# A change to a kernel

A Trainium2 kernel in raw Bass. Each change is traced through the code before it is run; then its result is given, and at the end why.

## The inputs

From the reference program:

~~~python
kernel_name = 'mk_decoder_preln_d1_seqx_r8_87e9a8'
~~~

The reference program's inputs, by name, type and shape:

~~~text
x: float32 [8, 128, 512]
ctx_4096: float32 [8, 128, 512]
L0_attn_Wqkv: float32 [512, 544]
L0_attn_Wo: float32 [512, 512]
L0_ffn_A_w: float32 [512, 512]
L0_ffn_B_w: float32 [512, 512]
L0_ffn_Wq_w: float32 [16, 512]
L0_ffn_keys: float32 [64, 16]
~~~

## The kernel

This version passes the check below. Parts that the changes do not touch are left out, as marked.

~~~python
from contextlib import ExitStack
import concourse.bass as bass
from concourse import mybir
F32 = mybir.dt.float32
F32R = mybir.dt.float32r
BF16 = mybir.dt.bfloat16
ALU = mybir.AluOpType
ACT = mybir.ActivationFunctionType
AX = mybir.AxisListType
NB, S, D = 8, 128, 512
NC = D // 128
HEADS, HD = 32, 16
HC = 128 // HD
EXPERTS, RANK, RDIM = 64, 8, 16
TAPS, TOPK = 9, 16
SCALING = 32.0 / TOPK
EPS = 1e-5
LOW = -3.0e38
# ... lines 19 to 28 stand in the diff
            return st.enter_context(nc.sbuf_tensor(name, shape, dt))
        def pb(name, dt=F32):
            return st.enter_context(nc.psum_tensor(name, [128, 512], dt))
# ... lines 32 to 49 stand in the diff
        maskt = sb("maskt", [128, 128], BF16)
        half_neg = sb("half_neg", [128, 1])
        stats1 = sb("stats1", [128, 6]); mv1 = sb("mv1", [128, 2]); ve1 = sb("ve1", [128, 1]); rstd1 = sb("rstd1", [128, 1])
# ... lines 53 to 94 stand in the diff
            stat3 mvr3 vadd3 rstdr3 hn_ready hT_ps hT_ready z_ps rq_ps rq_ready sc_ps sc_ready top_c esc_ready gate_step zg_ready zgT_ps zgT_ready
            ffn_ps c_done out_done""".split()
        s = {n: sem(n) for n in names}
        def freed(eng, name, value):
            if not isinstance(value, int) or value > 0:
                eng.wait_ge(s[name], value)
        def hold(eng, name, value):
            eng.wait_ge(s[name], value)
            if not isinstance(value, int):
                eng.sem_inc(s["held"], 1)
        block = st.enter_context(nc.Block())
        def turns(eng, body):
            body(0, None, None)
            body(1, 0, None)
            body(2, 1, 0)
            with eng.Fori(3, NB) as i:
                body(i, i - 1, i - 2)
            body(None, NB - 1, NB - 2)
            body(None, None, NB - 1)
        @block.sync
        def _(sp):
            sp.dma_start(x_all[:, 0, :], x[0]).then_inc(s["in_x0"], 16)
            sp.dma_start(mat[:, IDENT, :], mats[:, IDENT, :]).then_inc(s["in_ident"], 16)
            sp.dma_start(w_qkv[:, :, :], wqkv.rearrange("(k p) n -> p k n", p=128)).then_inc(s["in_wqkv"], 16)
            sp.dma_start(bmask[:, :], blockmask).then_inc(s["in_small"], 16)
            sp.dma_start(idb[:, :], identb).then_inc(s["in_small"], 16)
# ... lines 121 to 144 stand in the diff
            turns(sp, body)
            sp.wait_ge(s["out_done"], 16 * NB)
        @block.gpsimd
        def _(pool):
            pool.memset(half_neg[:, :], -0.5).then_inc(s["const_ready"], 1)
# ... lines 150 to 166 stand in the diff
            rstd(0, "mvr1", "vadd1", "rstdr1", mv1, ve1, rstd1)
            pool.wait_ge(s["in_wqkv"], 16)
            for j in range(HC):
                pool.tensor_copy(w_krep[:, :, j, :], w_qkv[:, :, HEADS * HD:HEADS * HD + HD]).then_inc(s["krep_ready"], 1)
            turns(pool, body)
        @block.scalar
        def _(act):
            def copy(dst, src):
                return act.activation(dst, src, ACT.Copy)
            def body(a, b, c):
                if a is not None:
                    act.wait_ge(s["xnT_ps"], a + 1)
                    freed(act, "kv_ps", a)
                    copy(xn_t[:, :, :], P[0][:, :]).then_inc(s["xnT_ready"], 1)
                if b is not None:
                    act.wait_ge(s["fctx_ps"], b * 4 + 1)
                    freed(act, "pe_ready", b)
                    copy(fv[:, :], P[5][:, :]).then_inc(s["fctx_ready"], 1)
                    act.wait_ge(s["fctx_ps"], b * 4 + 2)
# ... lines 186 to 198 stand in the diff
                    act.wait_ge(s["sc_ps"], c + 1)
                    copy(sc[:, :], P[6][:, 128:128 + EXPERTS]).then_inc(s["sc_ready"], 1)
                if b is not None:
                    freed(act, "po_ready", b)
                    act.wait_ge(s["fctx_ps"], b * 4 + 3)
                    copy(gv[:, :], P[5][:, :]).then_inc(s["fctx_ready"], 1)
# ... lines 205 to 207 left out
                if b is not None:
                    act.wait_ge(s["fctx_ps"], b * 4 + 4)
                    copy(gvx[:, :], P[5][:, :]).then_inc(s["fctx_ready"], 1)
                    act.wait_ge(s["corr_ps"], b + 1)
                    freed(act, "wtap_step", b * 3)
# ... lines 213 to 219 stand in the diff
                    for n in range(NC):
                        act.activation(ecorr[:, n, :], corr[:, n, :], ACT.Exp, bias=negtop[:, n:n + 1]).then_inc(s["ecorr_ready"], 1)
                for n, j in enumerate(JORDER):
                    if a is not None:
                        if n == 0:
                            freed(act, "pv_ps", a)
                        act.wait_ge(s["kl_ps"], a * 8 + n + 1)
                        act.activation(probs[:, j, :], P[n % 2][:, :], ACT.Exp).then_inc(s["exp_ready"], 1)
# ... lines 228 to 233 stand in the diff
            def moments(n, src, stats, mv, stat, mvr):
                dve.bn_stats(stats[:, :], src).then_inc(s[stat], 1)
                hold(dve, stat, n + 1)
                dve.bn_aggr(mv[:, :], stats[:, :]).then_inc(s[mvr], 1)
            def normalize(n, dst, src, mv, rs, rstdr, ready):
                dve.wait_ge(s[rstdr], n + 1)
# ... lines 240 to 246 stand in the diff
                dve.wait_ge(s["top_c"], c * 6 + 1)
                dve.tensor_scalar(negs[:, :], st8a[:, 0:1], -1.0, None, ALU.mult).then_inc(s["top_c"], 1)
                dve.match_replace(sc2[:, :], st8a[:, :], sc[:, :], LOW).then_inc(s["top_c"], 1)
                hold(dve, "top_c", c * 6 + 3)
                dve.max(st8b[:, :], sc2[:, :]).then_inc(s["top_c"], 1)
                hold(dve, "top_c", c * 6 + 4)
                dve.match_replace(sc3[:, :], st8b[:, :], sc2[:, :], LOW).then_inc(s["top_c"], 1)
                dve.wait_ge(s["top_c"], c * 6 + 5)
                dve.wait_ge(s["esc_ready"], c + 1)
                dve.scalar_tensor_tensor(out=gate[:, :], in0=sc3[:, :], scalar=PICKED, in1=esc[:, :], op0=ALU.is_lt,
                                         op1=ALU.mult).then_inc(s["top_c"], 1)
                dve.wait_ge(s["top_c"], c * 6 + 6)
                dve.tensor_reduce(gsum[:, :], gate[:, :], AX.X, ALU.add).then_inc(s["gate_step"], 1)
                dve.wait_ge(s["gate_step"], c * 3 + 1)
                dve.reciprocal(grec[:, :], gsum[:, :]).then_inc(s["gate_step"], 1)
                dve.wait_ge(s["gate_step"], c * 3 + 2)
                dve.tensor_scalar(gate2[:, :], gate[:, :], grec[:, :], SCALING, ALU.mult, ALU.mult).then_inc(s["gate_step"], 1)
                dve.wait_ge(s["gate_step"], c * 3 + 3)
                dve.wait_ge(s["z_ps"], c + 1)
                dve.tensor_tensor(zg[:, :].rearrange("p (e r) -> p e r", r=RANK), P[7][:, :].rearrange("p (e r) -> p e r", r=RANK),
                                  gate2[:, :].rearrange("p (e o) -> p e o", o=1).broadcast_to([128, EXPERTS, RANK]),
                                  ALU.mult).then_inc(s["zg_ready"], 1)
            def delays(b):
                hold(dve, "corr_ready", b + 1)
                for n in range(NC):
                    dve.max(top8[:, n, :], corr[:, n, :]).then_inc(s["top_a"], 1)
                dve.wait_ge(s["top_a"], b * 5 + 4)
                dve.tensor_scalar(negtop[:, :], top8[:, :, 0], -1.0, None, ALU.mult).then_inc(s["top_a"], 1)
                for n in range(NC):
                    dve.match_replace(corr2[:, n, :], top8[:, n, :], corr[:, n, :], LOW).then_inc(s["top_b"], 1)
                for n in range(NC):
                    hold(dve, "top_b", b * 13 + n + 1)
                    dve.max(next8[:, n, :], corr2[:, n, :]).then_inc(s["top_b"], 1)
                dve.wait_ge(s["top_b"], b * 13 + 8)
# ... lines 281 to 290 stand in the diff
                dve.wait_ge(s["wtap_step"], b * 3 + 2)
                dve.reciprocal(wrec[:, :], wsum[:, :]).then_inc(s["wtap_step"], 1)
                dve.wait_ge(s["wtap_step"], b * 3 + 3)
                dve.tensor_tensor(wtap[:, :, :], wtap[:, :, :], wrec[:, :].rearrange("p (n o) -> p n o", o=1).broadcast_to([128, NC, S]),
                                  ALU.mult).then_inc(s["wtap_ready"], 1)
            def body(a, b, c):
                if b is not None:
# ... lines 298 to 318 stand in the diff
                    hold(dve, "a_done", b + 1)
                    moments(b, x_all[:, b, :], stats2, mv2, "stat2", "mvr2")
                if a is not None:
                    row_max(a, 0)
# ... lines 323 to 333 stand in the diff
                    dve.tensor_scalar(nm_hi[:, :], P[2][0:HEADS, 0:S], -1.0, None, ALU.mult).then_inc(s["nmax_ready"], 1)
                    dve.wait_ge(s["nmax_ready"], a * 2 + 1)
                    dve.scalar_tensor_tensor(out=nm_lo[:, :], in0=P[2][0:HEADS, 0:S], scalar=-1.0, in1=nm_hi[:, :],
                                             op0=ALU.mult, op1=ALU.subtract).then_inc(s["nmax_ready"], 1)
                if b is not None:
                    dve.wait_ge(s["fq_ps"], b + 1)
# ... lines 340 to 347 stand in the diff
                    dve.wait_ge(s["xnT_ps"], a + 1)
                    normalize(a + 1, xn[:, :], x_all[:, a + 1, :], mv1, rstd1, "rstdr1", "xn_ready")
                if c is not None:
                    dve.wait_ge(s["ffn_ps"], c + 1)
# ... lines 352 to 359 stand in the diff
                    dve.tensor_tensor(po2[:, :], P[5][:, :], gvx[:, :], ALU.mult).then_inc(s["po_ready"], 1)
                    dve.wait_ge(s["inv_ps"], b + 1)
                    dve.tensor_tensor(x_all[:, b, :], x_all[:, b, :], P[4][:, :], ALU.add).then_inc(s["b_done"], 1)
                    hold(dve, "b_done", b + 1)
# ... lines 364 to 374 stand in the diff
        def _(pe):
            ident = mat[:, IDENT, :]
            def transposes(bank, src, signal):
# ... lines 378 to 393 stand in the diff
                ch, hf = n // 2, n % 2
                pe.matmul(P[n % 2][:, :], q_hi[:, ch, :], kb_hi[:, 4 * hf:4 * hf + 4, :], start=True, stop=False)
                pe.matmul(P[n % 2][:, :], idb[:, :], tab[:, ch, 4 * hf:4 * hf + 4, :], start=False, stop=True).then_inc(s["ql_ps"], 1)
# ... lines 397 to 412 stand in the diff
                    pe.wait_ge(s["xn_ready"], a + 1)
                    freed(pe, "exp_ready", a * 8)
# ... lines 415 to 425 stand in the diff
                    if first:
                        pe.wait_ge(s["in_wqkv"], 16)
                    pe.wait_ge(s["xnT_ready"], a + 1)
                    for n in range(NC):
                        for k in range(NC):
                            last = pe.matmul(P[1][:, n * S:(n + 1) * S], w_qkv[:, k, n * 128:(n + 1) * 128], xn_t[:, k, :],
                                             start=(k == 0), stop=(k == NC - 1))
                    last.then_inc(s["q_ps"], 1)
                    if first:
                        pe.wait_ge(s["krep_ready"], HC)
                    for k in range(NC):
                        pe.matmul(P[0][:, 0:S], w_krep[:, k, :, :], xn_t[:, k, :], start=(k == 0), stop=(k == NC - 1))
                    for k in range(NC):
                        last = pe.matmul(P[0][:, S:S + HD], xn_t[:, k, :], w_qkv[:, k, HEADS * HD + HD:], start=(k == 0), stop=(k == NC - 1))
                    last.then_inc(s["kv_ps"], 1)
# ... lines 441 to 453 stand in the diff
                if first:
                    pe.wait_ge(s["in_small"], 16 * 2)
                    pe.wait_ge(s["in_tab"], 16)
# ... lines 457 to 459 left out
                if c is not None:
                    pe.wait_ge(s["hT_ready"], c + 1)
                    for k in range(NC):
                        last = pe.matmul(P[6][0:RDIM, 0:S], w_rq[:, k, :], h_t[:, k, :], start=(k == 0), stop=(k == NC - 1))
                    last.then_inc(s["rq_ps"], 1)
                    freed(pe, "c_done", c)
                if a is not None:
# ... lines 467 to 473 stand in the diff
                            pe.wait_ge(s["rq_ready"], c + 1)
# ... lines 475 to 479 left out
                if b is not None:
                    context(b, GV, 2)
                    pe.wait_ge(s["qn_ready"], b + 1)
                    freed(pe, "b_done", b)
# ... lines 484 to 492 stand in the diff
                    for n in range(NC):
                        ch = slice(n * 128, (n + 1) * 128)
                        pe.matmul(P[4][:, ch], pr1[:, ch], mat[:, CR1, :], start=True, stop=False)
                        last = pe.matmul(P[4][:, ch], pr2[:, ch], mat[:, CR2, :], start=False, stop=True)
                    last.then_inc(s["corr_ps"], 1)
                if c is not None:
                    pe.wait_ge(s["zg_ready"], c + 1)
# ... lines 500 to 509 stand in the diff
                    if b is not None and n == WT_AT:
                        pe.wait_ge(s["wtap_ready"], b + 1)
                        transposes(4, wtap[:, :, :].rearrange("p n t -> p (n t)"), "wT_ps")
                    if b is not None and n == WT_AT + 1:
                        pe.wait_ge(s["wT_ready"], b + 1)
                        pe.matmul(P[4][:, :], mat[:, FWD, :], wtap_t[:, :], start=True, stop=True).then_inc(s["fw_ps"], 1)
                        pe.wait_ge(s["fctx_ready"], b * 4 + 4)
# ... lines 517 to 524 stand in the diff
                if a is not None:
                    if b is not None:
                        pe.wait_ge(s["a_done"], b + 1)
                    pe.wait_ge(s["nmax_ready"], a * 2 + 2)
                    for half in range(2):
                        pe.wait_ge(s["exp_ready"], a * 8 + 4 * half + 4)
                        for bank, lhs in ((2, vpad), (3, onesp)):
                            for j in JORDER[4 * half:4 * half + 4]:
                                g = 32 * (j // 2)
                                last = pe.matmul(P[bank][g:g + 32, :], lhs[:, j % 2, :], probs[:, j, :], start=(half == 0), stop=(half == 1))
                    last.then_inc(s["pv_ps"], 1)
            pe.wait_ge(s["in_ident"], 16)
            turns(pe, body)
def _constants():
# ... lines 539 to 548 left out
    fv = fwd.copy()
# ... lines 550 to 565 left out
    ei2 = np.concatenate([-se, se], 0)
    ei2[0] = 0.0
    ei2[hlf] = 0.0
    co, so = 2 * np.cos(wo_.T * tt) / L, 2 * np.sin(wo_.T * tt) / L
    oi1 = np.concatenate([co, co], 0)
    oi2 = np.concatenate([-so, so], 0)
    mats = np.stack([fwd, fv, swap, gv, gvx, gwd, cr1, cr2, ei1 / 2, ei2 / 2, oi1 / 2, oi2 / 2, np.eye(L)], 1).astype(np.float32)
    bf = mybir.dt.np(BF16)
    slopes = ((2.0 ** (-2.0 ** (-(np.log2(HEADS) - 3)))) ** np.arange(1, HEADS + 1)).astype(np.float32)
    pos = np.arange(S)
# ... lines 576 to 594 stand in the diff
    import concourse.bacc as bacc
    from concourse.bass_utils import run_bass_kernel_spmd
    nc = bacc.Bacc("TRN2", target_bir_lowering=False, num_devices=1)
    arrays = {
        "x": x, "ctx": ctx_4096, "wqkv": L0_attn_Wqkv, "wo": L0_attn_Wo, "a_t": np.asarray(L0_ffn_A_w).T,
        "b_t": np.asarray(L0_ffn_B_w).T, "wq_t": np.asarray(L0_ffn_Wq_w).T, "keys_t": np.asarray(L0_ffn_keys).T,
        **_constants(),
    }
    arrays = {f"in_{n}": np.ascontiguousarray(v) for n, v in arrays.items()}
    args = [nc.dram_tensor(n, v.shape, mybir.dt.from_np(v.dtype), kind="ExternalInput").ap() for n, v in arrays.items()]
# ... lines 605 to 608 left out
~~~

## The check

Each version is built for the chip and then run in the instruction-level simulator with its race detector on. The run must end, and the outputs must be finite and agree with the reference within bounds. A version can fail by a data race, a semaphore race, a deadlock, NaN or inf, wrong values, a read of memory that it has not written, or a refusal by the build. The simulator fills memory that was never written with NaN and refuses most reads of bytes that still belong to an earlier tile. The race detector takes semaphore waits and drains, with what follows from them, as order. Queue order serves between TensorE's matmuls and transposes, except in the row-tile case below; on another engine it does not order a compute instruction's write after an earlier compute instruction's read, whatever the distance. It also counts as data races, when nothing orders them, two engines on one PSUM bank and 32-partition quadrant, reads included; two matmuls from different row tiles of one tiling mode into one bank and quadrant; and two Pool instructions in which different Q7 cores both read or both write the same 16 partitions, the cores being counted from each operand's start partition. A wait on an engine's compute instruction covers its earlier compute instructions. Most reads of SBUF or PSUM bytes last written under another tensor's name are refused, padding included.

## Change 1, to the kernel above

~~~diff
--- before.py
+++ after.py
@@ -19,10 +19,13 @@
 PICKED = -1.0e38
 (FWD, FV, FVX, GV, GVX, GWD, CR1, CR2, EI1, EI2, OI1, OI2, IDENT) = range(13)
 NMATS = 13
-NCONST = 5
+NCONST = 4
 WT_AT = 4
+PAIRS = [(0, 0), (0, 1), (0, 2), (1, 0), (1, 1), (2, 0)]
+QROWS = len(PAIRS) * HD
+KROWS = QROWS + 5
 JORDER = [0, 2, 4, 6, 1, 3, 5, 7]
-def decoder_layer(nc, x, ctx_in, wqkv, wo, a_t, b_t, wq_t, keys_t, mats, table, rank_l, rank_r, blockmask, ones_pad, identb, causal, out):
+def decoder_layer(nc, x, ctx_in, wqkv, wo, a_t, b_t, wq_t, keys_t, mats, table, rank_l, rank_r, blockmask, parts, ones_pad, identb, causal, out):
     st = ExitStack()
     with st:
         def sb(name, shape, dt=F32):
@@ -32,18 +35,21 @@
         def sem(name):
             return st.enter_context(nc.semaphore(name))
         x_all = sb("x_all", [128, NB + 1, D])
-        ctx_all = sb("ctx_all", [128, NB, D])
+        ctx_raw = sb("ctx_raw", [128, D])
         mat = sb("mat", [128, NMATS, 128])
         w_qkv = sb("w_qkv", [128, NC, HEADS * HD + 2 * HD])
         w_krep = sb("w_krep", [128, NC, HC, HD])
-        w_o = sb("w_o", [128, NC, D])
-        w_a = sb("w_a", [128, NC, D])
-        w_b = sb("w_b", [128, NC, D])
+        stage = sb("stage", [128, NC, D])
+        w_o = [sb(f"w_o{h}", [128, NC, D], F32R) for h in range(2)]
+        w_a = [sb(f"w_a{h}", [128, NC, D], F32R) for h in range(2)]
+        w_b = [sb(f"w_b{h}", [128, NC, D], F32R) for h in range(2)]
+        mctx = [sb(f"mctx{h}", [128, 4, 128], F32R) for h in range(2)]
+        ctx_h = [sb(f"ctx_h{h}", [128, D], F32R) for h in range(2)]
         w_rq = sb("w_rq", [128, NC, RDIM])
         w_keys = sb("w_keys", [RDIM, EXPERTS])
         tab = sb("tab", [128, NC, HC, S], BF16)
         rank_lhs = sb("rank_lhs", [128, 128], BF16)
-        rank_rhs = sb("rank_rhs", [128, NC, HC, S], BF16)
+        part_mask = sb("part_mask", [128, 3])
         bmask = sb("bmask", [128, HC])
         onesp = sb("onesp", [128, 2, 32])
         idb = sb("idb", [128, 128], BF16)
@@ -53,42 +59,48 @@
         xn = sb("xn", [128, D])
         xn_t = sb("xn_t", [128, NC, S])
         q_hi = sb("q_hi", [128, NC, S], F32R)
-        q_lo = sb("q_lo", [128, NC, S], F32R)
+        q_part = [sb(f"q_part{n}", [128, NC * S], BF16) for n in range(3)]
+        q_rest = sb("q_rest", [128, NC * S])
         k_hi = sb("k_hi", [128, S], F32R)
-        k_lo = sb("k_lo", [128, S])
+        k_f = sb("k_f", [128, S])
+        k_part = [sb(f"k_part{n}", [128, S], BF16) for n in range(3)]
+        k_rest = sb("k_rest", [128, S])
+        k_stack = [sb(f"k_stack{n}", [128, S], BF16) for n in range(3)]
         kb_hi = sb("kb_hi", [128, HC, S], F32R)
-        kb_lo = sb("kb_lo", [128, HC, S], F32R)
+        q_stack = sb("q_stack", [KROWS, HC, NC, S], BF16)
         vpad = sb("vpad", [128, 2, 32])
-        rowmax = sb("rowmax", [128, HEADS])
+        rowmax = sb("rowmax", [128, HC, NC])
         nm_hi = sb("nm_hi", [HEADS, S], BF16)
         nm_lo = sb("nm_lo", [HEADS, S], BF16)
         probs = sb("probs", [128, HC, NC * S])
         rsum = sb("rsum", [128, D])
-        attn_t = sb("attn_t", [128, D])
+        attn_h = [sb(f"attn_h{h}", [128, D], F32R) for h in range(2)]
         stats2 = sb("stats2", [128, 6]); mv2 = sb("mv2", [128, 2]); ve2 = sb("ve2", [128, 1]); rstd2 = sb("rstd2", [128, 1])
         qn = sb("qn", [128, D])
         fv = sb("fv", [128, D]); fvx = sb("fvx", [128, D]); gv = sb("gv", [128, D]); gvx = sb("gvx", [128, D])
         pr1 = sb("pr1", [128, D]); pr2 = sb("pr2", [128, D])
-        corr = sb("corr", [128, NC, S]); corr2 = sb("corr2", [128, NC, S]); corr3 = sb("corr3", [128, NC, S])
+        corr = sb("corr", [128, NC, S]); corr2 = sb("corr2", [128, NC, S])
         top8 = sb("top8", [128, NC, 8]); next8 = sb("next8", [128, NC, 8]); ninth = sb("ninth", [128, NC, 8])
         negtop = sb("negtop", [128, NC])
         ecorr = sb("ecorr", [128, NC, S])
         wtap = sb("wtap", [128, NC, S]); wsum = sb("wsum", [128, NC]); wrec = sb("wrec", [128, NC])
         wtap_t = sb("wtap_t", [128, D])
-        pe1 = sb("pe1", [128, D]); pe2 = sb("pe2", [128, D]); po1 = sb("po1", [128, D]); po2 = sb("po2", [128, D])
+        po1 = sb("po1", [128, D]); po2 = sb("po2", [128, D])
         stats3 = sb("stats3", [128, 6]); mv3 = sb("mv3", [128, 2]); ve3 = sb("ve3", [128, 1]); rstd3 = sb("rstd3", [128, 1])
         hn = sb("hn", [128, D])
         h_t = sb("h_t", [128, NC, S])
+        h_h = [sb(f"h_h{h}", [128, NC, S], F32R) for h in range(2)]
         rq_t = sb("rq_t", [RDIM, S])
         sc = sb("sc", [128, EXPERTS]); sc2 = sb("sc2", [128, EXPERTS]); sc3 = sb("sc3", [128, EXPERTS])
         st8a = sb("st8a", [128, 8]); st8b = sb("st8b", [128, 8]); negs = sb("negs", [128, 1])
         esc = sb("esc", [128, EXPERTS]); gate = sb("gate", [128, EXPERTS]); gsum = sb("gsum", [128, 1]); grec = sb("grec", [128, 1])
         gate2 = sb("gate2", [128, EXPERTS])
         zg = sb("zg", [128, D])
-        zg_t = sb("zg_t", [128, NC, S])
+        zg_h = [sb(f"zg_h{h}", [128, NC, S], F32R) for h in range(2)]
+        q_dram = nc.dram_tensor("q_parts", (3, 128, NC * S), BF16).ap()
         P = [pb(f"bank{i}") for i in range(8)]
-        names = """held krep_ready in_ident in_ctx0 in_rank in_x0 in_x in_ctx in_mat in_wqkv in_wo in_wa in_wb in_wr in_small in_tab const_ready
-            stat1 mvr1 vadd1 rstdr1 xn_ready xnT_ps xnT_ready q_ps qhi_ready qlo_ready kv_ps khi_ready klo_ready kb_ready v_ready
+        names = """held krep_ready in_ident in_rank in_x0 in_x in_ctx in_mat in_wqkv in_wo in_wa in_wb in_wr in_small in_tab const_ready
+            stat1 mvr1 vadd1 rstdr1 xn_ready xnT_ps xnT_ready q_ps qhi_ready q1_ready qrest_ready q2_ready q3_ready kv_ps khi_ready kf_ready kstep kstack_ready kb_ready v_ready q_sent q_stacked attn_f attn_hi hT_hi hT_lo zgT_hi wsplit mctx_ready ctx_hi ctx_ready
             ql_ps ql_max maxT_ps nmax_ready rank_ready kl_ps exp_ready pv_ps rsum_ready attn_ready wo_ps a_done
             stat2 mvr2 vadd2 rstdr2 qn_ready fq_ps fctx_ps fctx_ready pr_ready corr_ps corr_ready top_a top_b ecorr_ready wtap_step wtap_ready
             wT_ps wT_ready fw_ps pe_ready fwo_ps po_ready inv_ps b_done
@@ -121,24 +133,36 @@
             sp.dma_start(tab[:, :, :, :], table).then_inc(s["in_tab"], 16)
             sp.dma_start(rank_lhs[:, :], rank_l).then_inc(s["in_rank"], 16)
             sp.dma_start(maskt[:, :], causal).then_inc(s["in_rank"], 16)
-            sp.wait_ge(s["const_ready"], NCONST)
-            sp.dma_start(rank_rhs[0:3, :, :, :], rank_r).then_inc(s["in_rank"], 16)
+            sp.dma_start(q_stack[QROWS:QROWS + 3, :, :, :], rank_r).then_inc(s["in_rank"], 16)
+            sp.dma_start(part_mask[:, :], parts).then_inc(s["in_rank"], 16)
             sp.dma_start(onesp[:, :, :], ones_pad).then_inc(s["in_rank"], 16)
             sp.dma_start(mat[:, 0:IDENT, :], mats[:, 0:IDENT, :]).then_inc(s["in_mat"], 16)
-            sp.dma_start(ctx_all[:, 0, :], ctx_in[0]).then_inc(s["in_ctx0"], 16)
-            sp.dma_start(w_o[:, :, :], wo.rearrange("(k p) n -> p k n", p=128)).then_inc(s["in_wo"], 16)
+            sp.dma_start(stage[:, :, :], wo.rearrange("(k p) n -> p k n", p=128)).then_inc(s["in_wo"], 16)
             sp.dma_start(x_all[:, 1:NB, :], x[1:NB].rearrange("b t d -> t b d")).then_inc(s["in_x"], 16)
-            sp.dma_start(ctx_all[:, 1:NB, :], ctx_in[1:NB].rearrange("b t d -> t b d")).then_inc(s["in_ctx"], 16)
             sp.dma_start(w_rq[:, :, :], wq_t.rearrange("(k p) n -> p k n", p=128)).then_inc(s["in_wr"], 16)
             sp.dma_start(w_keys[:, :], keys_t).then_inc(s["in_wr"], 16)
-            sp.dma_start(w_a[:, :, :], a_t.rearrange("(k p) n -> p k n", p=128)).then_inc(s["in_wa"], 16)
-            sp.dma_start(w_b[:, :, :], b_t.rearrange("(k p) n -> p k n", p=128)).then_inc(s["in_wb"], 16)
             def body(a, b, c):
                 if a is not None:
-                    hold(sp, "nmax_ready", a * 2 + 2)
+                    freed(sp, "ctx_ready", a)
+                    sp.dma_start(ctx_raw[:, :], ctx_in[bass.ds(a, 1)].rearrange("b t d -> (b t) d")).then_inc(s["in_ctx"], 16)
+                    if isinstance(a, int) and a == 1:
+                        sp.wait_ge(s["wsplit"], 4)
+                        sp.dma_start(stage[:, :, :], b_t.rearrange("(k p) n -> p k n", p=128)).then_inc(s["in_wb"], 16)
+                    freed(sp, "q_stacked", a * 96)
+                    for n, ready in enumerate(("q1_ready", "q2_ready", "q3_ready")):
+                        sp.wait_ge(s[ready], a + 1)
+                        sp.dma_start(q_dram[n], q_part[n][:, :]).then_inc(s["q_sent"], 16)
                     freed(sp, "kl_ps", a * 8)
-                    sp.dma_start(rank_rhs[3:4, :, :, :], nm_hi[:, :]).then_inc(s["rank_ready"], 16)
-                    sp.dma_start(rank_rhs[4:5, :, :, :], nm_lo[:, :]).then_inc(s["rank_ready"], 16)
+                    sp.wait_ge(s["q_sent"], a * 48 + 48)
+                    for n, (qp, _) in enumerate(PAIRS):
+                        sp.dma_start(q_stack[n * HD:(n + 1) * HD, :, :, :], q_dram[qp].rearrange("(j d) n -> d j n", d=HD)
+                                     ).then_inc(s["q_stacked"], 16)
+                    sp.wait_ge(s["nmax_ready"], a * 2 + 2)
+                    sp.dma_start(q_stack[QROWS + 3:QROWS + 4, :, :, :], nm_hi[:, :]).then_inc(s["rank_ready"], 16)
+                    sp.dma_start(q_stack[QROWS + 4:QROWS + 5, :, :, :], nm_lo[:, :]).then_inc(s["rank_ready"], 16)
+                    if isinstance(a, int) and a == 0:
+                        sp.wait_ge(s["wsplit"], 2)
+                        sp.dma_start(stage[:, :, :], a_t.rearrange("(k p) n -> p k n", p=128)).then_inc(s["in_wa"], 16)
                 if c is not None:
                     hold(sp, "c_done", c + 1)
                     sp.dma_start(out[bass.ds(c, 1)].rearrange("b t d -> (b t) d"), x_all[:, c, :]).then_inc(s["out_done"], 16)
@@ -150,17 +174,30 @@
             pool.memset(ninth[:, :, :], LOW).then_inc(s["const_ready"], 1)
             pool.memset(vpad[:, :, :], 0.0).then_inc(s["const_ready"], 1)
             pool.memset(x_all[:, NB, :], 0.0).then_inc(s["const_ready"], 1)
-            pool.memset(rank_rhs[:, :, :, :], 0.0).then_inc(s["const_ready"], 1)
             def rstd(n, mvr, vadd, rstdr, mv, ve, rs):
                 hold(pool, mvr, n + 1)
                 pool.tensor_scalar(ve[:, :], mv[:, 1:2], EPS, None, ALU.add).then_inc(s[vadd], 1)
                 pool.wait_ge(s[vadd], n + 1)
                 pool.tensor_tensor(rs[:, :], ve[:, :], half_neg[:, :], ALU.pow).then_inc(s[rstdr], 1)
+            def split_context(n):
+                freed(pool, "fctx_ps", n * 4)
+                hold(pool, "in_ctx", n * 16 + 16)
+                pool.tensor_copy(ctx_h[0][:, :], ctx_raw[:, :]).then_inc(s["ctx_hi"], 1)
+                pool.wait_ge(s["ctx_hi"], n + 1)
+                pool.tensor_tensor(ctx_h[1][:, :], ctx_raw[:, :], ctx_h[0][:, :].bitcast(F32), ALU.subtract).then_inc(s["ctx_ready"], 1)
             def body(a, b, c):
+                if a is not None:
+                    pool.wait_ge(s["qrest_ready"], a + 1)
+                    freed(pool, "q_sent", a * 48)
+                    pool.tensor_copy(q_part[1][:, :], q_rest[:, :]).then_inc(s["q2_ready"], 1)
+                    pool.wait_ge(s["q2_ready"], a + 1)
+                    pool.tensor_tensor(q_part[2][:, :], q_rest[:, :], q_part[1][:, :], ALU.subtract).then_inc(s["q3_ready"], 1)
                 if b is not None:
                     rstd(b, "mvr2", "vadd2", "rstdr2", mv2, ve2, rstd2)
                 if a is not None:
                     rstd(a + 1, "mvr1", "vadd1", "rstdr1", mv1, ve1, rstd1)
+                if a is not None:
+                    split_context(a)
                 if b is not None:
                     rstd(b, "mvr3", "vadd3", "rstdr3", mv3, ve3, rstd3)
             pool.wait_ge(s["const_ready"], NCONST)
@@ -186,13 +223,22 @@
                     copy(fvx[:, :], P[5][:, :]).then_inc(s["fctx_ready"], 1)
                 if a is not None:
                     act.wait_ge(s["q_ps"], a + 1)
-                    freed(act, "kl_ps", a * 8)
+                    freed(act, "q_sent", a * 48)
+                    act.activation(q_part[0][:, :], P[1][:, :], ACT.Copy, scale=HD ** -0.5).then_inc(s["q1_ready"], 1)
                     act.activation(q_hi[:, :, :], P[1][:, :], ACT.Copy, scale=HD ** -0.5).then_inc(s["qhi_ready"], 1)
                     act.wait_ge(s["kv_ps"], a + 1)
+                    copy(k_f[:, :], P[0][:, 0:S]).then_inc(s["kf_ready"], 1)
                     copy(k_hi[:, :], P[0][:, 0:S]).then_inc(s["khi_ready"], 1)
+                if isinstance(a, int) and a == 1:
+                    act.wait_ge(s["in_wa"], 16)
+                    copy(w_a[0][:, :, :], stage[:, :, :]).then_inc(s["wsplit"], 1)
+                if b is not None:
+                    act.wait_ge(s["attn_f"], b + 1)
+                    copy(attn_h[0][:, :], rsum[:, :]).then_inc(s["attn_hi"], 1)
                 if c is not None:
                     act.wait_ge(s["hT_ps"], c + 1)
                     freed(act, "z_ps", c)
+                    copy(h_h[0][:, :, :], P[6][:, :]).then_inc(s["hT_hi"], 1)
                     copy(h_t[:, :, :], P[6][:, :]).then_inc(s["hT_ready"], 1)
                     act.wait_ge(s["rq_ps"], c + 1)
                     copy(rq_t[:, :], P[6][0:RDIM, 0:S]).then_inc(s["rq_ready"], 1)
@@ -213,7 +259,7 @@
                     copy(corr[:, :, :], P[4][:, :]).then_inc(s["corr_ready"], 1)
                 if c is not None:
                     act.wait_ge(s["zgT_ps"], c + 1)
-                    copy(zg_t[:, :, :], P[6][:, :]).then_inc(s["zgT_ready"], 1)
+                    copy(zg_h[0][:, :, :], P[6][:, :]).then_inc(s["zgT_hi"], 1)
                 if b is not None:
                     act.wait_ge(s["top_a"], b * 5 + 5)
                     act.wait_ge(s["corr_ready"], b + 1)
@@ -228,6 +274,14 @@
                     if b is not None and n == WT_AT:
                         act.wait_ge(s["wT_ps"], b + 1)
                         copy(wtap_t[:, :], P[4][:, :]).then_inc(s["wT_ready"], 1)
+                if isinstance(a, int) and a == 0:
+                    act.wait_ge(s["in_mat"], 16)
+                    copy(mctx[0][:, :, :], mat[:, FV:FV + 4, :]).then_inc(s["mctx_ready"], 1)
+                    act.wait_ge(s["in_wo"], 16)
+                    copy(w_o[0][:, :, :], stage[:, :, :]).then_inc(s["wsplit"], 1)
+                if isinstance(a, int) and a == 1:
+                    act.wait_ge(s["in_wb"], 16)
+                    copy(w_b[0][:, :, :], stage[:, :, :]).then_inc(s["wsplit"], 1)
             turns(act, body)
         @block.vector
         def _(dve):
@@ -240,7 +294,7 @@
                 dve.tensor_scalar(dst, src, mv[:, 0:1], rs[:, 0:1], ALU.subtract, ALU.mult).then_inc(s[ready], 1)
             def row_max(a, n):
                 dve.wait_ge(s["ql_ps"], a * 8 + n + 1)
-                dve.tensor_reduce(rowmax[:, 4 * n:4 * n + 4], P[n % 2][:, :].rearrange("p (j k) -> p j k", k=S), AX.X, ALU.max).then_inc(s["ql_max"], 1)
+                dve.tensor_reduce(rowmax[:, 4 * (n % 2):4 * (n % 2) + 4, n // 2], P[n % 2][:, :].rearrange("p (j k) -> p j k", k=S), AX.X, ALU.max).then_inc(s["ql_max"], 1)
             def router(c):
                 hold(dve, "sc_ready", c + 1)
                 dve.max(st8a[:, :], sc[:, :]).then_inc(s["top_c"], 1)
@@ -281,10 +335,10 @@
                 dve.tensor_copy(ninth[:, :, 0], next8[:, :, 0]).then_inc(s["top_b"], 1)
                 hold(dve, "top_b", b * 13 + 9)
                 for n in range(NC):
-                    dve.match_replace(corr3[:, n, :], ninth[:, n, :], corr2[:, n, :], LOW).then_inc(s["top_b"], 1)
+                    dve.match_replace(corr2[:, n, :], ninth[:, n, :], corr2[:, n, :], LOW).then_inc(s["top_b"], 1)
                 dve.wait_ge(s["top_b"], b * 13 + 13)
                 dve.wait_ge(s["ecorr_ready"], b * 4 + 4)
-                dve.scalar_tensor_tensor(out=wtap[:, :, :], in0=corr3[:, :, :], scalar=PICKED, in1=ecorr[:, :, :],
+                dve.scalar_tensor_tensor(out=wtap[:, :, :], in0=corr2[:, :, :], scalar=PICKED, in1=ecorr[:, :, :],
                                          op0=ALU.is_lt, op1=ALU.mult).then_inc(s["wtap_step"], 1)
                 dve.wait_ge(s["wtap_step"], b * 3 + 1)
                 dve.tensor_reduce(wsum[:, :], wtap[:, :, :], AX.X, ALU.add).then_inc(s["wtap_step"], 1)
@@ -298,21 +352,40 @@
                     dve.wait_ge(s["pv_ps"], b + 1)
                     dve.reciprocal(rsum[:, :], P[3][:, :]).then_inc(s["rsum_ready"], 1)
                     dve.wait_ge(s["rsum_ready"], b + 1)
-                    dve.tensor_tensor(attn_t[:, :], P[2][:, :], rsum[:, :], ALU.mult).then_inc(s["attn_ready"], 1)
-                if a is not None:
+                    dve.tensor_tensor(rsum[:, :], P[2][:, :], rsum[:, :], ALU.mult).then_inc(s["attn_f"], 1)
+                if a is not None:
+                    dve.wait_ge(s["q1_ready"], a + 1)
                     dve.wait_ge(s["qhi_ready"], a + 1)
-                    dve.scalar_tensor_tensor(out=q_lo[:, :, :], in0=P[1][:, :].rearrange("p (c t) -> p c t", c=NC), scalar=HD ** -0.5,
-                                             in1=q_hi[:, :, :].bitcast(F32), op0=ALU.mult, op1=ALU.subtract).then_inc(s["qlo_ready"], 1)
+                    freed(dve, "q3_ready", a)
+                    dve.scalar_tensor_tensor(out=q_rest[:, :], in0=P[1][:, :], scalar=HD ** -0.5, in1=q_part[0][:, :],
+                                             op0=ALU.mult, op1=ALU.subtract).then_inc(s["qrest_ready"], 1)
                     dve.wait_ge(s["khi_ready"], a + 1)
-                    dve.tensor_tensor(k_lo[:, :], P[0][:, 0:S], k_hi[:, :].bitcast(F32), ALU.subtract).then_inc(s["klo_ready"], 1)
                     for par in range(2):
                         dve.tensor_copy(vpad[:, par, HD * par:HD * par + HD], P[0][:, S:S + HD]).then_inc(s["v_ready"], 1)
-                    mask_b = bmask[:, :].rearrange("p (j o) -> p j o", o=1).broadcast_to([128, HC, S])
                     dve.tensor_tensor(kb_hi[:, :, :], k_hi[:, :].bitcast(F32).rearrange("p (o t) -> p o t", o=1).broadcast_to([128, HC, S]),
-                                      mask_b, ALU.mult).then_inc(s["kb_ready"], 1)
-                    dve.wait_ge(s["klo_ready"], a + 1)
-                    dve.tensor_tensor(kb_lo[:, :, :], k_lo[:, :].rearrange("p (o t) -> p o t", o=1).broadcast_to([128, HC, S]),
-                                      mask_b, ALU.mult).then_inc(s["kb_ready"], 1)
+                                      bmask[:, :].rearrange("p (j o) -> p j o", o=1).broadcast_to([128, HC, S]),
+                                      ALU.mult).then_inc(s["kb_ready"], 1)
+                if b is not None:
+                    dve.wait_ge(s["attn_hi"], b + 1)
+                    dve.tensor_tensor(attn_h[1][:, :], rsum[:, :], attn_h[0][:, :].bitcast(F32), ALU.subtract).then_inc(s["attn_ready"], 1)
+                if a is not None:
+                    dve.tensor_copy(k_part[0][:, :], k_f[:, :]).then_inc(s["kstep"], 1)
+                    dve.wait_ge(s["kstep"], a * 6 + 1)
+                    dve.tensor_tensor(k_rest[:, :], k_f[:, :], k_part[0][:, :], ALU.subtract).then_inc(s["kstep"], 1)
+                    dve.scalar_tensor_tensor(out=k_stack[0][:, :], in0=k_part[0][:, :], scalar=part_mask[:, 0:1], in1=rank_lhs[:, :],
+                                             op0=ALU.mult, op1=ALU.add).then_inc(s["kstep"], 1)
+                    dve.wait_ge(s["kstep"], a * 6 + 2)
+                    dve.tensor_copy(k_part[1][:, :], k_rest[:, :]).then_inc(s["kstep"], 1)
+                    dve.wait_ge(s["kstep"], a * 6 + 4)
+                    dve.tensor_tensor(k_part[2][:, :], k_rest[:, :], k_part[1][:, :], ALU.subtract).then_inc(s["kstep"], 1)
+                    dve.scalar_tensor_tensor(out=k_stack[1][:, :], in0=k_part[1][:, :], scalar=part_mask[:, 1:2], in1=k_stack[0][:, :],
+                                             op0=ALU.mult, op1=ALU.add).then_inc(s["kstep"], 1)
+                    dve.wait_ge(s["kstep"], a * 6 + 6)
+                    dve.scalar_tensor_tensor(out=k_stack[2][:, :], in0=k_part[2][:, :], scalar=part_mask[:, 2:3], in1=k_stack[1][:, :],
+                                             op0=ALU.mult, op1=ALU.add).then_inc(s["kstack_ready"], 1)
+                if isinstance(a, int) and a == 1:
+                    dve.wait_ge(s["wsplit"], 3)
+                    dve.tensor_tensor(w_a[1][:, :, :], stage[:, :, :], w_a[0][:, :, :].bitcast(F32), ALU.subtract).then_inc(s["wsplit"], 1)
                 if b is not None:
                     dve.wait_ge(s["wo_ps"], b + 1)
                     dve.tensor_tensor(x_all[:, b, :], x_all[:, b, :], P[3][:, :], ALU.add).then_inc(s["a_done"], 1)
@@ -323,11 +396,14 @@
                     row_max(a, 1)
                 if b is not None:
                     normalize(b, qn[:, :], x_all[:, b, :], mv2, rstd2, "rstdr2", "qn_ready")
+                if c is not None:
+                    dve.wait_ge(s["hT_ready"], c + 1)
+                    freed(dve, "z_ps", c)
+                    dve.tensor_tensor(h_h[1][:, :, :], P[6][:, :].rearrange("p (c t) -> p c t", c=NC), h_h[0][:, :, :].bitcast(F32),
+                                      ALU.subtract).then_inc(s["hT_lo"], 1)
                 if a is not None:
                     for n in range(2, 8):
                         row_max(a, n)
-                if c is not None:
-                    router(c)
                 if a is not None:
                     dve.wait_ge(s["maxT_ps"], a + 1)
                     freed(dve, "rank_ready", a * 32)
@@ -340,8 +416,14 @@
                     dve.wait_ge(s["fctx_ready"], b * 4 + 2)
                     dve.tensor_tensor(pr1[:, :], P[4][:, :], fv[:, :], ALU.mult)
                     dve.tensor_tensor(pr2[:, :], P[4][:, :], fvx[:, :], ALU.mult).then_inc(s["pr_ready"], 1)
+                if c is not None:
+                    router(c)
                 if a is not None:
                     moments(a + 1, x_all[:, a + 1, :], stats1, mv1, "stat1", "mvr1")
+                if c is not None:
+                    dve.wait_ge(s["zgT_hi"], c + 1)
+                    dve.tensor_tensor(zg_h[1][:, :, :], P[6][:, :].rearrange("p (c t) -> p c t", c=NC), zg_h[0][:, :, :].bitcast(F32),
+                                      ALU.subtract).then_inc(s["zgT_ready"], 1)
                 if b is not None:
                     delays(b)
                 if a is not None:
@@ -352,8 +434,8 @@
                     dve.tensor_tensor(x_all[:, c, :], x_all[:, c, :], P[7][:, :], ALU.add).then_inc(s["c_done"], 1)
                 if b is not None:
                     dve.wait_ge(s["fw_ps"], b + 1)
-                    dve.tensor_tensor(pe1[:, :], P[4][:, :], fv[:, :], ALU.mult)
-                    dve.tensor_tensor(pe2[:, :], P[4][:, :], fvx[:, :], ALU.mult).then_inc(s["pe_ready"], 1)
+                    dve.tensor_tensor(pr1[:, :], P[4][:, :], fv[:, :], ALU.mult)
+                    dve.tensor_tensor(pr2[:, :], P[4][:, :], fvx[:, :], ALU.mult).then_inc(s["pe_ready"], 1)
                     dve.wait_ge(s["fwo_ps"], b + 1)
                     dve.wait_ge(s["fctx_ready"], b * 4 + 4)
                     dve.tensor_tensor(po1[:, :], P[5][:, :], gv[:, :], ALU.mult)
@@ -364,11 +446,20 @@
                     moments(b, x_all[:, b, :], stats3, mv3, "stat3", "mvr3")
                     freed(dve, "hT_ps", b)
                     normalize(b, hn[:, :], x_all[:, b, :], mv3, rstd3, "rstdr3", "hn_ready")
+                if isinstance(a, int) and a == 0:
+                    dve.wait_ge(s["mctx_ready"], 1)
+                    dve.tensor_tensor(mctx[1][:, :, :], mat[:, FV:FV + 4, :], mctx[0][:, :, :].bitcast(F32), ALU.subtract).then_inc(s["mctx_ready"], 1)
+                    dve.wait_ge(s["wsplit"], 1)
+                    dve.tensor_tensor(w_o[1][:, :, :], stage[:, :, :], w_o[0][:, :, :].bitcast(F32), ALU.subtract).then_inc(s["wsplit"], 1)
+                if isinstance(a, int) and a == 1:
+                    dve.wait_ge(s["wsplit"], 5)
+                    dve.tensor_tensor(w_b[1][:, :, :], stage[:, :, :], w_b[0][:, :, :].bitcast(F32), ALU.subtract).then_inc(s["wsplit"], 1)
             dve.wait_ge(s["in_x0"], 16)
             moments(0, x_all[:, 0, :], stats1, mv1, "stat1", "mvr1")
             normalize(0, xn[:, :], x_all[:, 0, :], mv1, rstd1, "rstdr1", "xn_ready")
             dve.wait_ge(s["const_ready"], NCONST)
             dve.wait_ge(s["in_small"], 16 * 2)
+            dve.wait_ge(s["in_rank"], 16 * 5)
             dve.wait_ge(s["in_x"], 16)
             turns(dve, body)
         @block.tensor
@@ -378,16 +469,20 @@
                 for n in range(NC):
                     last = pe.transpose(P[bank][:, n * 128:(n + 1) * 128], src[:, n * 128:(n + 1) * 128], ident)
                 last.then_inc(s[signal], 1)
+            def halves(acc, lhs, rhs, start, stop):
+                pe.matmul(acc, lhs[0], rhs[1], start=start, stop=False)
+                pe.matmul(acc, lhs[1], rhs[0], start=False, stop=False)
+                return pe.matmul(acc, lhs[0], rhs[0], start=False, stop=stop)
             def context(b, slot, n):
                 if n:
                     pe.wait_ge(s["fctx_ready"], b * 4 + n)
                 else:
                     freed(pe, "po_ready", b)
-                pe.matmul(P[5][:, :], mat[:, slot, :], ctx_all[:, b, :], start=True, stop=True).then_inc(s["fctx_ps"], 1)
+                halves(P[5][:, :], [m[:, slot - FV, :] for m in mctx], [r[:, :] for r in ctx_h], True, True).then_inc(s["fctx_ps"], 1)
             def scores_by_query(a, n):
                 if n == 0:
-                    pe.wait_ge(s["kb_ready"], a * 2 + 1)
-                    pe.wait_ge(s["qlo_ready"], a + 1)
+                    pe.wait_ge(s["kb_ready"], a + 1)
+                    pe.wait_ge(s["qrest_ready"], a + 1)
                     pe.wait_ge(s["v_ready"], a * 2 + 2)
                 if n >= 2:
                     pe.wait_ge(s["ql_max"], a * 8 + n - 1)
@@ -397,16 +492,14 @@
             def scores_by_key(a, n):
                 j = JORDER[n]
                 if n == 0:
-                    pe.wait_ge(s["kb_ready"], a * 2 + 2)
+                    pe.wait_ge(s["kstack_ready"], a + 1)
+                    pe.wait_ge(s["q_stacked"], a * 96 + 96)
                     pe.wait_ge(s["rank_ready"], a * 32 + 32)
                 if n >= 2:
                     pe.wait_ge(s["exp_ready"], a * 8 + n - 1)
-                pe.matmul(P[n % 2][:, :], kb_hi[:, j, :], q_hi[:, :, :], start=True, stop=False)
-                pe.matmul(P[n % 2][:, :], kb_lo[:, j, :], q_hi[:, :, :], start=False, stop=False)
-                pe.matmul(P[n % 2][:, :], kb_hi[:, j, :], q_lo[:, :, :], start=False, stop=False)
                 pe.matmul(P[n % 2][:, :], maskt[:, :], idb[:, :].rearrange("p (o t) -> p o t", o=1).broadcast_to([128, NC, S]),
-                          start=False, stop=False)
-                pe.matmul(P[n % 2][:, :], rank_lhs[:, :], rank_rhs[:, :, j, :], start=False, stop=True).then_inc(s["kl_ps"], 1)
+                          start=True, stop=False)
+                pe.matmul(P[n % 2][:, :], k_stack[2][0:KROWS, :], q_stack[:, j, :, :], start=False, stop=True).then_inc(s["kl_ps"], 1)
             def body(a, b, c):
                 first = isinstance(a, int) and a == 0
                 if a is not None:
@@ -415,11 +508,10 @@
                     transposes(0, xn[:, :], "xnT_ps")
                 if isinstance(b, int) and b == 0:
                     pe.wait_ge(s["in_mat"], 16)
-                    pe.wait_ge(s["in_ctx0"], 16)
-                    pe.wait_ge(s["in_wo"], 16)
-                if isinstance(b, int) and b == 1:
-                    pe.wait_ge(s["in_ctx"], 16)
-                if b is not None:
+                    pe.wait_ge(s["mctx_ready"], 2)
+                    pe.wait_ge(s["wsplit"], 2)
+                if b is not None:
+                    pe.wait_ge(s["ctx_ready"], b + 1)
                     context(b, FV, 0)
                     context(b, FVX, 1)
                 if a is not None:
@@ -441,13 +533,12 @@
                 if b is not None:
                     pe.wait_ge(s["attn_ready"], b + 1)
                     for k in range(NC):
-                        last = pe.matmul(P[3][:, :], attn_t[:, k * 128:(k + 1) * 128], w_o[:, k, :], start=(k == 0), stop=(k == NC - 1))
+                        last = halves(P[3][:, :], [m[:, k * 128:(k + 1) * 128] for m in attn_h], [w[:, k, :] for w in w_o], k == 0, k == NC - 1)
                     last.then_inc(s["wo_ps"], 1)
                 if c is not None:
                     if isinstance(c, int) and c == 0:
                         pe.wait_ge(s["in_wr"], 32)
-                        pe.wait_ge(s["in_wa"], 16)
-                        pe.wait_ge(s["in_wb"], 16)
+                        pe.wait_ge(s["wsplit"], 6)
                     pe.wait_ge(s["hn_ready"], c + 1)
                     freed(pe, "zgT_ready", c)
                     transposes(6, hn[:, :], "hT_ps")
@@ -467,7 +558,9 @@
                     scores_by_query(a, 2)
                 for k in range(NC):
                     if c is not None:
-                        last = pe.matmul(P[7][:, :], h_t[:, k, :], w_a[:, k, :], start=(k == 0), stop=(k == NC - 1))
+                        if k == 0:
+                            pe.wait_ge(s["hT_lo"], c + 1)
+                        last = halves(P[7][:, :], [m[:, k, :] for m in h_h], [w[:, k, :] for w in w_a], k == 0, k == NC - 1)
                         if k == NC - 1:
                             last.then_inc(s["z_ps"], 1)
                         if k == 1:
@@ -484,9 +577,9 @@
                     pe.matmul(P[4][:, :], mat[:, FWD, :], qn[:, :], start=True, stop=True).then_inc(s["fq_ps"], 1)
                 if a is not None:
                     if b is not None:
-                        pe.wait_ge(s["attn_ready"], b + 1)
+                        pe.wait_ge(s["attn_f"], b + 1)
                     pe.wait_ge(s["ql_max"], a * 8 + 8)
-                    pe.transpose(P[2][0:HEADS, 0:S], rowmax[:, :], ident).then_inc(s["maxT_ps"], 1)
+                    pe.transpose(P[2][0:HEADS, 0:S], rowmax[:, :, :].rearrange("p j c -> p (j c)"), ident).then_inc(s["maxT_ps"], 1)
                 if b is not None:
                     context(b, GVX, 3)
                     pe.wait_ge(s["pr_ready"], b + 1)
@@ -500,10 +593,10 @@
                     transposes(6, zg[:, :], "zgT_ps")
                     pe.wait_ge(s["zgT_ready"], c + 1)
                     for k in range(NC):
-                        last = pe.matmul(P[7][:, :], zg_t[:, k, :], w_b[:, k, :], start=(k == 0), stop=(k == NC - 1))
+                        last = halves(P[7][:, :], [m[:, k, :] for m in zg_h], [w[:, k, :] for w in w_b], k == 0, k == NC - 1)
                     last.then_inc(s["ffn_ps"], 1)
                 if first:
-                    pe.wait_ge(s["in_rank"], 16 * 4)
+                    pe.wait_ge(s["in_rank"], 16 * 5)
                 for n in range(8):
                     if a is not None:
                         scores_by_key(a, n)
@@ -517,8 +610,8 @@
                         pe.matmul(P[5][:, :], mat[:, GWD, :], wtap_t[:, :], start=True, stop=True).then_inc(s["fwo_ps"], 1)
                 if b is not None:
                     pe.wait_ge(s["pe_ready"], b + 1)
-                    pe.matmul(P[4][:, :], mat[:, EI1, :], pe1[:, :], start=True, stop=False)
-                    pe.matmul(P[4][:, :], mat[:, EI2, :], pe2[:, :], start=False, stop=False)
+                    pe.matmul(P[4][:, :], mat[:, EI1, :], pr1[:, :], start=True, stop=False)
+                    pe.matmul(P[4][:, :], mat[:, EI2, :], pr2[:, :], start=False, stop=False)
                     pe.wait_ge(s["po_ready"], b + 1)
                     pe.matmul(P[4][:, :], mat[:, OI1, :], po1[:, :], start=False, stop=False)
                     pe.matmul(P[4][:, :], mat[:, OI2, :], po2[:, :], start=False, stop=True).then_inc(s["inv_ps"], 1)
@@ -576,19 +669,22 @@
     table = slopes.reshape(1, NC, HC, 1) * pos.reshape(1, 1, 1, S).astype(np.float32)
     table = np.where(pos.reshape(1, 1, 1, S) > pos.reshape(S, 1, 1, 1), np.float32(-1e30), table).astype(bf)
     rank_l = np.zeros((128, 128), bf)
-    rank_l[0:3] = pos.astype(bf)
-    rank_l[3:5] = 1.0
-    rank_r = np.zeros((3, NC, HC, S), bf)
+    rank_l[QROWS:QROWS + 3] = pos.astype(bf)
+    rank_l[QROWS + 3:QROWS + 5] = 1.0
+    rank_r = np.zeros((3, HC, NC, S), bf)
     rest = slopes.copy()
     for n in range(3):
         part = rest.astype(bf)
-        rank_r[n] = part.reshape(NC, HC, 1)
+        rank_r[n] = part.reshape(NC, HC, 1).transpose(1, 0, 2)
         rest = rest - part.astype(np.float32)
     blockmask = (np.arange(128)[:, None] // HD == np.arange(HC)[None, :]).astype(np.float32)
+    parts = np.zeros((128, 3), np.float32)
+    for n, (_, kp) in enumerate(PAIRS):
+        parts[n * HD:(n + 1) * HD, kp] = 1.0
     ones_pad = np.zeros((128, 2, 32), np.float32)
     ones_pad[:, 0, :HD] = 1.0
     ones_pad[:, 1, HD:] = 1.0
-    return {"mats": mats, "table": table, "rank_l": rank_l, "rank_r": rank_r, "blockmask": blockmask, "ones_pad": ones_pad,
+    return {"mats": mats, "table": table, "rank_l": rank_l, "rank_r": rank_r, "blockmask": blockmask, "parts": parts, "ones_pad": ones_pad,
             "identb": np.eye(128).astype(bf), "causal": np.where(pos[None, :] > pos[:, None], np.float32(-1e30), np.float32(0)).astype(bf)}
 def kernel(x, ctx_4096, L0_attn_Wqkv, L0_attn_Wo, L0_ffn_A_w, L0_ffn_B_w, L0_ffn_Wq_w, L0_ffn_keys):
     import numpy as np
~~~

### Trace

1. Hunks in order.
- Constants: `NCONST` 5 to 4, `PAIRS` (6), `QROWS` = 96, `KROWS` = 101, new input `parts`.
- SBUF: `ctx_raw`, `stage`, split pairs `w_o`, `w_a`, `w_b`, `mctx`, `ctx_h`, `attn_h`, `h_h`, `zg_h`, bf16 `q_part`, `k_part`, `k_stack`, `q_stack`; `corr3`, `pe1`, `pe2` removed; DRAM `q_parts`.
- Sync: per-turn context load, `stage` reloads, `q_dram` sends, six `q_stack` loads, two max rows.
- Pool: `q2_ready`, `q3_ready`, `split_context`; one memset removed.
- Scalar: `q1_ready`, `kf_ready`, `attn_hi`, `hT_hi` (bank 6), `zgT_hi` (bank 6), weight halves.
- Vector: `rowmax` layout, in-place `corr2`, `attn_f`, `q_rest`, k stack, `hT_lo` (bank 6), `zgT_ready` (bank 6), router moved, `pr1`/`pr2` reused, weight low halves.
- TensorE: `halves`, new waits, `scores_by_key` with two matmuls, bank 7 from halves.
- Constants function: row and order changes.

2. Do the constants add up? The memsets printed are `half_neg`, `ninth`, `vpad`, `x_all`: four, equal to `NCONST`. `in_rank` increments come from `rank_lhs`, `maskt`, `q_stack[QROWS:QROWS + 3]`, `part_mask`, `onesp`: five, so 80 is reachable.

3. Space, bytes per partition:
- x_all 18432, ctx_raw 2048, mat 6656, w_qkv 8704, w_krep 2048, stage 8192: 46080.
- Six weight halves 49152, mctx and ctx_h 8192, w_rq and w_keys 512, tab 8192: 112128.
- rank_lhs, masks, onesp, idb, maskt 1068; xn, xn_t, q_hi 6144; q_part 3072; q_rest 2048; k_hi and k_f 1024; k parts, rest, stacks 2048: 127532.
- kb_hi 4096, q_stack 8192, vpad, rowmax, nm 896, probs 16384, rsum 2048, attn_h 4096: 163244.
- qn 2048, the four context copies 8192, pr 4096, corr pair 4096, ecorr, wtap, wtap_t 6144, po 4096: 191916.
- hn, h_t, h_h 8192, rq_t 512, router tensors 1536, zg and zg_h 6144: 208300. Top-8 tensors 384, small ones 248: 208932.

The Trainium skill's SBUF page gives about 208 KiB usable, 212992 bytes. About 4060 bytes remain, more than a little rounding of the tiny tensors needs.

4. Is `q_stack` fully written before `q_stack[:, j, :, :]` is read over 101 rows? Six DMAs cover rows 0 to 95 (16 rows each), `rank_r` covers 96 to 98, and `nm_hi`, `nm_lo` cover 99 and 100. PE waits `q_stacked` 96, `rank_ready` 32 and `in_rank` 80 in turn 0. Layout: `(j d) n -> d j n` puts q[j*16+d, c*128+t] at [d, j, c, t]. `rowmax[:, 4 * (n % 2):..., n // 2]` transposed as `(j c)` matches rows 99 and 100. The `rank_r` array is (3, HC, NC, S), also matching. Closed.

5. The k stack: `w_krep` holds 8 copies of k, so row n*16+d of `k_part` is k[d], selected by `part_mask`. `kstep` counts in turn 0: part0 is 1, rest 2, stack0 3, part1 4, part2 5, stack1 6; the waits 1, 2, 4, 6 come before each reader. `k_f` is covered by the wait on `khi_ready`, issued later on the same engine. Reuse in turn 1 is behind `pv_ps` 1, which follows `kl_ps` and thus `kstack_ready` 1. Closed.

6. The q parts: Scalar rewrites `q_part[0]` after `q_sent` a*48, and the sends waited on q1, q2, q3, hence on `q_rest`. Vector rewrites `q_rest` after `q3_ready` a. `q_dram` is rewritten after `q_stacked` a*96, and `q_stack` after `kl_ps` a*8. Bank 1 is rewritten by PE after `qrest_ready`; bank 0 after `kb_ready` and `v_ready` a*2+2. No open pair.

7. Could `stage` and `wsplit` form a cycle? Turn 0: Scalar w_o[0] gives 1, Vector w_o[1] gives 2, Sync then loads a_t. Turn 1: Scalar w_a[0] gives 3, Vector w_a[1] gives 4, Sync loads b_t, Scalar gives 5, Vector gives 6 at the end of turn 1. PE asks for 6 in turn 2. Vector's wait for 3 needs Scalar past `attn_hi`, which needs `attn_f`, issued by Vector earlier. No cycle, and each reload follows both readers.

8. Context: `split_context(1)` waits `fctx_ps` 4, all four uses of block 0, while `ctx_raw` is reloaded after `ctx_ready` 1. Closed. The attention halves: `rsum` is next rewritten after `pv_ps`, which PE reaches after its `attn_ready` wait. Closed.

9. Bank 6, zg side: Scalar copies after `zgT_ps`; Vector waits `zgT_hi`, subtracts from `P[6]`, then raises `zgT_ready`. PE waits `zgT_ready` before going on, and the next transpose has `freed(pe, "zgT_ready", c)`. Ordered.

10. Bank 6, h side, turn 2 with c = 0. PE issues `transposes(6, hn[:, :], "hT_ps")`. Scalar copies `h_h[0]` (`hT_hi`), then `h_t` (`hT_ready` 1). Vector waits `hT_ready` 1 and reads all of `P[6][:, :]` for `h_h[1]`, raising `hT_lo` 1. Who else is released by `hT_ready` 1? PE: `pe.wait_ge(s["hT_ready"], c + 1)` followed at once by `pe.matmul(P[6][0:RDIM, 0:S], w_rq[:, k, :], h_t[:, k, :], ...)`. That writes partitions 0 to 15, columns 0 to 127 of the bank Vector reads.

11. Does another wait order the two? PE's wait for `hT_lo` stands at `if k == 0:` in the bank 7 loop, after the rq matmuls and `scores_by_query(a, 2)`. Lines 457 to 459 are left out, but they are unchanged and cannot name `hT_lo`. To order indirectly they would need a Vector signal issued after the subtraction; the first such are the `row_max(a, 2)` onward signals, whose scores PE issues only after rq. In the reverse direction, Vector waits only for `hT_ready` and `freed(dve, "z_ps", c)`, which at c = 0 is nothing and later concerns the previous block. Neither direction is ordered.

12. Consequence: PE write against Vector read, same bytes and same bank and quadrant. Vector still has `row_max(a, 0)`, `row_max(a, 1)` and `normalize` in front of the subtraction, so rq results may already replace h values. Scalar's `rq_t` copy from bank 6 after `rq_ps` is likewise unordered with Vector's read. The Trainium skill's PSUM page calls a TensorE write beside a VectorE read of one bank and quadrant a collision raising an error.

13. Remaining places: in-place `corr2` has the `top_b` waits 9 and 13 around it; `pr1`/`pr2` are rewritten after `fw_ps`, behind the corr matmuls. The moved router still precedes the `zgT_hi` wait, and PE reaches `zg_ready` after `pr_ready`, which Vector raises before the router. No deadlock there.

14. Weighing: the bank 6 pair in steps 10 to 12 lacks order on every schedule, from c = 0 on. Corrupted low halves of h would be a later symptom of the same fault. Build limits appear met and no cycle was found, so the forecast is a data race on bank 6 between Vector's `h_h[1]` subtraction and PE's rq matmuls.

Verdict before the run: it fails with a data race (chance of passing: 4 in 100).

### Result

The version failed with a data race.

~~~text
PsumBankConflict: PSUM bank conflict (core 0): DVE READ(bank6) and the earlier PE WRITE(bank6) both use PSUM bank 6, partitions 0-31, and nothing orders them: the earlier instruction is PE instruction #255 and engine DVE is only synchronized with PE instructions through #251.
Prior Instruction I-1696 :  PE Matmult out=[dt.float32@bank6_set:[[512, 16], [1, 128]]] in=[dt.float32@h_t_set+384:[[512, 128], [1, 128]], dt.float32@w_rq_set+48:[[64, 128], [1, 16]]] start_tensor_calc=False stop_tensor_calc=True tile_size=(128, 32) tile_position=(0, 0)  update:S[rq_ps]++1
Current Instruction I-847 : DVE TensorTensor wait:S[hT_ready]>=1 out=[dt.float32r@h_h1_set:[[512, 128], [1, 512]]] in=[dt.float32@bank6_set:[[512, 128], [1, 512]], dt.float32@h_h0_set:[[512, 128], [1, 512]]] op=AluOpType.subtract  update:S[hT_lo]++1
~~~

## Trying a fix

Steps 10 to 12 found this fault. DVE I-847 is the `h_h[1]` subtraction, waiting only for `hT_ready`; PE I-1696, instruction #255, is the last rq matmul, and DVE is synchronized through #251 only. PE's `hT_lo` wait must precede the first rq matmul; that also orders Scalar's `rq_t` read.

~~~diff
--- before.py
+++ after.py
@@ -551,4 +551,5 @@
                 if c is not None:
                     pe.wait_ge(s["hT_ready"], c + 1)
+                    pe.wait_ge(s["hT_lo"], c + 1)
                     for k in range(NC):
                         last = pe.matmul(P[6][0:RDIM, 0:S], w_rq[:, k, :], h_t[:, k, :], start=(k == 0), stop=(k == NC - 1))
@@ -559,6 +560,4 @@
                 for k in range(NC):
                     if c is not None:
-                        if k == 0:
-                            pe.wait_ge(s["hT_lo"], c + 1)
                         last = halves(P[7][:, :], [m[:, k, :] for m in h_h], [w[:, k, :] for w in w_a], k == 0, k == NC - 1)
                         if k == NC - 1:
~~~

PE now enters the rq matmuls only after Vector's read of bank 6, and the later bank 7 loop stays covered. The new risk is a cycle: Vector needs `row_max(a, 1)` before `hT_lo`, so scores 0 and 1 must already be issued, likely in the left-out lines 457 to 459. The `wo_ps` signal behind `mvr2` also precedes rq. The zg side already waits. A hidden later fault or wrong value remains possible, but no count changes, so passing is likely. Chance of passing: 84 in 100.

The patched version passed the check.

The run confirms that nothing unordered is left on bank 6 and that the earlier `hT_lo` wait makes no cycle, which the forecast had left to likely contents of lines 457 to 459; the patched version was not run on a chip. The patch cures the fault and keeps the whole change. It gives up any overlap of Vector's subtraction with the rq matmuls. Dropping the later wait was tested only together with the move.

## Why change 1 failed

The rule is in the check: two engines on one PSUM bank and quadrant, reads included, need an order. Before the change Scalar's copy to `h_t` alone read the transposed data, and PE's `hT_ready` wait covered it.

A chip would be harmed too when the accesses meet: the Trainium skill's PSUM page says that a TensorE write beside a VectorE read there raises `PSUM_COLLISION` and spoils the read, and rq results could replace h values before Vector reads them. No chip run shows this.

The trace in hindsight. Steps 10 and 11 decided it, naming the reported pair and both missing orders. One step is false: step 7, "Vector's wait for 3 needs Scalar past `attn_hi`". Scalar's `copy(w_a[0][:, :, :], stage[:, :, :])`, which brings `wsplit` to 3, is issued before its `attn_f` wait and `attn_hi` copy; the claim of no cycle stands.

Step 11 set aside the left-out lines 457 to 459; the message confirms that nothing there orders the pair. Step 12's second conflict, Scalar's `rq_t` copy beside Vector's read, is not named by the message; both are reads of one bank by two engines, which the check counts too. In the patched version `rq_ps` follows `hT_lo`, so this pair is ordered as well.

The failing version was built and run as far as the race report, so the build accepted its space. The pass shows no deadlock for the patched version.

To carry over. When a second engine gains a read of a PSUM bank and quadrant that the matmul engine reuses, check that the reuse is ordered after that new reader, by its own wait or through others, and not only after the old one.
